# A change to a kernel

A Trainium2 kernel in raw Bass. Each change is traced through the code before it is run; then its result is given, and at the end why.

## The inputs

The reference program's inputs, by name, type and shape:

~~~text
x: float32 [8, 128, 256]
ctx_1024: float32 [8, 128, 128]
g_xattn: float32 [1]
g_ffn: float32 [1]
L0_xattn_Wq: float32 [256, 256]
L0_xattn_bq: float32 [256]
L0_xattn_Wk: float32 [128, 256]
L0_xattn_bk: float32 [256]
L0_xattn_Wv: float32 [128, 256]
L0_xattn_bv: float32 [256]
L0_xattn_Wkv_dca: float32 [128, 512]
L0_xattn_bkv_dca: float32 [512]
L0_xattn_qn_w: float32 [16]
L0_xattn_qn_b: float32 [16]
L0_xattn_kn_w: float32 [16]
L0_xattn_kn_b: float32 [16]
L0_xattn_kn_dca_w: float32 [16]
L0_xattn_kn_dca_b: float32 [16]
L0_xattn_Wo: float32 [256, 256]
L0_xattn_bo: float32 [256]
L0_ffn_W_up: float32 [1024, 256]
L0_ffn_b_up: float32 [1024]
L0_ffn_W_down: float32 [128, 1024]
L0_ffn_b_down: float32 [128]
L0_ffn_W_q: float32 [1024, 128]
L0_ffn_keys: float32 [8, 45, 2, 64]
L0_ffn_down_embed: float32 [2048, 128]
L0_ffn_up_embed: float32 [2048, 256]
~~~

## The kernel

This version passes the check below. Parts that the changes do not touch are left out, as marked.

~~~python
from contextlib import ExitStack
import concourse.bass as bass
from concourse import mybir
def gated_xattn_peer_kernel(
    nc: bass.Bass,
    x: bass.AP,
    x_t: bass.AP,
    y_t: bass.AP,
    gates: bass.AP,
    w_q: bass.AP,
    b_q: bass.AP,
    w_kv: bass.AP,
    b_kv: bass.AP,
    ln_wb: bass.AP,
    w_o: bass.AP,
    b_o: bass.AP,
    w_up_t: bass.AP,
    b_up: bass.AP,
    w_down_t: bass.AP,
    b_down: bass.AP,
    w_ret: bass.AP,
    keys_t: bass.AP,
# ... lines 23 to 26 left out
):
# ... lines 28 to 31 left out
    ALU = mybir.AluOpType
    ACT = mybir.ActivationFunctionType
    X = mybir.AxisListType.X
    P = 128
    B, S, D = x.shape
    DY, KEYS = y_t.shape[1:]
    DCA = 16
    MAIN = KEYS - DCA
    H, HD = 16, D // 16
    G = D // P
    HG = H // G
    DC = w_up_t.shape[1]
    NC = DC // P
    NK = keys_t.shape[2]
    NH, K = 8, 8
    HK = NH * K
    NE = 2048
    EC = NE // P
    PAIRS = P // 2
    QP = 16
    EPS_X, EPS_QK = 1e-5, 1e-6
    SCALE = HD ** -0.5
    ctx = ExitStack()
    with ctx:
        def sb(name, shape, dt=f32):
            return ctx.enter_context(nc.sbuf_tensor(name, shape, dt))
        def ps(name, shape, dt=f32):
            return ctx.enter_context(nc.psum_tensor(name, shape, dt))
        def sem(name):
            return ctx.enter_context(nc.semaphore(name))
# ... lines 62 to 65 left out
        mean_w = sb("mean_w", [P, P])
        iota_p = sb("iota_p", [P, 1])
        iota8 = sb("iota8", [P, K, 2 * HK], bf16)
        iota_hi = sb("iota_hi", [P, 2 * EC, PAIRS], bf16)
        iota_lo = sb("iota_lo", [P, P, PAIRS], bf16)
        minus_half = sb("minus_half", [P, B])
        bq_t = sb("bq_t", [P, D])
        bkv_sb = sb("bkv_sb", [2, 2 * D])
        side_rows = sb("side_rows", [2, P])
        wb = sb("wb", [P, 6])
        bo_t = sb("bo_t", [P, D])
        gate_in = sb("gate_in", [P, 2])
        gate = sb("gate", [P, 2])
        half_gate = sb("half_gate", [P, 1])
# ... lines 80 to 87 left out
        means = sb("means", [P, 6, H])
# ... lines 89 to 92 left out
        def heads_area(i, h):
            return area[:, i * H * P:(i + 1) * H * P].rearrange("p (h c) -> p h c", h=h)
        def mask_area(i, a):
            return area[:, i * PAIRS * P // 2:(i + 1) * PAIRS * P // 2].bitcast(bf16).rearrange("p (a b) -> p a b", a=a)
# ... lines 97 to 100 left out
        SUM = HD
# ... lines 102 to 105 left out
        wq_sb = area2[:, 0:512].rearrange("p (g n) -> p g n", g=G)
        wkv_sb = area2[:, 512:1536].rearrange("p (a n) -> p a n", a=2)
        wo_sb = area2[:, 1536:2048].rearrange("p (g n) -> p g n", g=G)
        qk = area2[:, 2048:2560].rearrange("p (h d) -> p h d", d=HD)
# ... lines 110 to 118 left out
        xrstd = sb("xrstd", [P, B])
        x_tile = area5[:, 0:D].rearrange("p (g c) -> p g c", g=G)
# ... lines 121 to 123 left out
        y_main = area5[:, 4 * D:4 * D + P]
        y_dca = area5[:, 4 * D + P:4 * D + 2 * P]
# ... lines 126 to 178 left out
        bank = [ps(f"bank{i}", [P, 512]) for i in range(4)]
        wide = ps("wide", [P, 2048])
        bank += [wide[:, i * 512:(i + 1) * 512] for i in range(4)]
        bank = [b[:, :] for b in bank]
        made = {}
        def s(name):
            if name not in made:
                made[name] = ctx.enter_context(nc.semaphore(name))
            return made[name]
        def reuse(eng, name, count):
            if not isinstance(count, int) or count > 0:
                eng.wait_ge(s(name), count)
        def wait_apart(eng, name):
            eng.sem_inc(s(name), 1)
        class Chain:
            def __init__(self, eng, name):
                self.eng, self.sem, self.base, self.n = eng, s(name), 0, 0
            def link(self, ins, meanwhile=None):
                self.n += 1
                ins.then_inc(self.sem, 1)
                if meanwhile:
                    meanwhile()
                self.eng.wait_ge(self.sem, self.base + self.n)
        def steps(eng, body, ahead, chain=None, behind=0, first=None, before={}):
            def step(t):
                if t in before:
                    before[t]()
                n0 = chain.n if chain else 0
                body(t)
                return chain.n - n0 if chain else 0
# ... lines 209 to 220 left out
        def at(t, *which):
            return isinstance(t, int) and t in which
        def there(t):
            return not isinstance(t, int) or 0 <= t < B
# ... lines 225 to 230 left out
        gather_bank = lambda t: (5, 6, 7, 4) if at(t, B - 1) else (5, 6, 7, 5)
        scatter_bank = lambda t: (0, 1, 3, 0) if at(t, B - 2) else (5, 6, 7, 5)
        block = ctx.enter_context(nc.Block())
        @block.sync
        def _(sp):
            def load_tile(t):
                reuse(sp, "kv_ps", t)
                sp.dma_start(x_tile[:, :, :], x_t[bass.ds(t, 1)].rearrange("a p g n -> (a p) g n")).then_inc(s("tile_in"), 16)
                sp.dma_start(y_main[:, 0:MAIN], y_t[bass.ds(t, 1), :, 0:MAIN].rearrange("a p n -> (a p) n")).then_inc(s("tile_in"), 16)
                sp.dma_start(y_dca[:, MAIN:P], y_t[bass.ds(t, 1), :, MAIN:P].rearrange("a p n -> (a p) n")).then_inc(s("tile_in"), 16)
            sp.dma_start(wq_sb[:, :, :], w_q.rearrange("(g p) n -> p g n", p=P)).then_inc(s("wqkv_in"), 16)
            sp.dma_start(wkv_sb[:, :, :], w_kv.rearrange("a p n -> p a n")).then_inc(s("wqkv_in"), 16)
            sp.dma_start(bq_t[:, :], b_q.unsqueeze(0).broadcast_to([P, D])).then_inc(s("wqkv_in"), 16)
            sp.dma_start(bkv_sb[:, :], b_kv).then_inc(s("wqkv_in"), 16)
            sp.dma_start(x1[:, :, :], x.rearrange("b p n -> p b n")).then_inc(s("x_in"), 16)
            sp.wait_ge(s("y_zero"), 2)
            load_tile(0)
            sp.dma_start(gate_in[:, :], gates.unsqueeze(0).broadcast_to([P, 2])).then_inc(s("gate_in"), 16)
            sp.dma_start(bo_t[:, :], b_o.unsqueeze(0).broadcast_to([P, D])).then_inc(s("gate_in"), 16)
            sp.dma_start(wb[:, :], ln_wb).then_inc(s("wb_in"), 16)
            sp.dma_start(wret_sb[:, :, :], w_ret.rearrange("(c p) n -> p c n", p=P)).then_inc(s("ret_in"), 16)
            sp.dma_start(keys_sb[:, :, :], keys_t).then_inc(s("ret_in"), 16)
            load_tile(1)
            sp.dma_start(wo_sb[:, :, :], w_o.rearrange("(g p) n -> p g n", p=P)).then_inc(s("wo_in"), 16)
            load_tile(2)
            sp.dma_start(wup_sb[:, :, :], w_up_t.rearrange("(g p) n -> p g n", p=P)).then_inc(s("ffn_in"), 16)
            sp.dma_start(bup_sb[:, :], b_up).then_inc(s("ffn_in"), 16)
            sp.dma_start(wdown_sb[:, :, :], w_down_t.rearrange("(c p) n -> p c n", p=P)).then_inc(s("ffn_in"), 16)
            sp.dma_start(bdown_sb[:, :], b_down).then_inc(s("ffn_in"), 16)
            load_tile(3)
            sp.dma_start(down_sb[:, :, :], down_t.rearrange("p (c r) -> p c r", r=P)).then_inc(s("experts_in"), 16)
            load_tile(4)
            sp.dma_start(up_sb[:, :, :], up.rearrange("(c r) n -> r c n", r=P)).then_inc(s("experts_in"), 16)
            with sp.Fori(5, B) as t:
                load_tile(t)
            def spread_lo(t):
                row = lo_scratch[bass.ds(t, 1)]
                sp.wait_ge(s("lo_ready"), t + 1)
                for side in range(2):
                    sp.dma_start(row[:, :, side, :].rearrange("a j k -> (a j) k"),
                                 lo_bf[side * PAIRS:(side + 1) * PAIRS, :]).then_inc(s("lo_stored"), 16)
                sp.wait_ge(s("lo_stored"), (t + 1) * 32)
                reuse(sp, "pick_r_ready", t)
                sp.dma_start(lo_all[:, :, :].rearrange("p a b -> p (a b)"),
                             row.rearrange("a j s k -> a (j s k)").broadcast_to([P, PAIRS * P])).then_inc(s("lo_all_in"), 16)
            def store(t):
                sp.wait_ge(s("y_ready"), t + 1)
                sp.dma_start(out[bass.ds(t, 1)].rearrange("a p n -> (a p) n"), y_out[:, :]).then_inc(s("y_stored"), 16)
            def experts(t):
                if there(t + 2):
                    spread_lo(t + 2)
                if there(t):
                    store(t)
            steps(sp, experts, 2)
            sp.wait_ge(s("y_stored"), 16 * B)
        @block.gpsimd
        def _(pool):
            chain = Chain(pool, "pool_step")
            link = chain.link
            pool.memset(y_main[:, :], 0.0).then_inc(s("y_zero"), 1)
            pool.memset(y_dca[:, :], 0.0).then_inc(s("y_zero"), 1)
            link(pool.memset(minus_half[:, :], -0.5))
            link(pool.memset(ident[:, :], 0.0))
            pool.affine_select(out=ident[:, :], in_=ident[:, :], compare_op=ALU.not_equal, fill=1.0, base=0,
                               pattern=[[-1, P]], channel_multiplier=1).then_inc(s("ident_ready"), 1)
            link(pool.memset(head_mask[:, :], 1.0))
            link(pool.affine_select(out=head_mask[:, :], in_=head_mask[:, :], compare_op=ALU.is_ge, fill=0.0,
                                    base=0, pattern=[[-HD, HG]], channel_multiplier=1))
            link(pool.affine_select(out=head_mask[:, :], in_=head_mask[:, :], compare_op=ALU.is_ge, fill=0.0,
                                    base=HD - 1, pattern=[[HD, HG]], channel_multiplier=-1))
            link(pool.memset(side_mask[:, :], 1.0))
            link(pool.affine_select(out=side_mask[:, 0:1], in_=side_mask[:, 0:1], compare_op=ALU.is_ge, fill=0.0,
                                    base=MAIN - 1, pattern=[[0, 1]], channel_multiplier=-1))
            pool.affine_select(out=side_mask[:, 1:2], in_=side_mask[:, 1:2], compare_op=ALU.is_ge, fill=0.0,
                               base=-MAIN, pattern=[[0, 1]], channel_multiplier=1).then_inc(s("side_mask_ready"), 1)
            pool.memset(mean_w[:, :], 1.0 / D).then_inc(s("mean_w_ready"), 1)
            link(pool.memset(side_rows[:, :], 1.0))
            link(pool.affine_select(out=side_rows[:, :], in_=side_rows[:, :], compare_op=ALU.is_ge, fill=0.0,
                                    base=0, pattern=[[1, P]], channel_multiplier=-MAIN))
            pool.affine_select(out=side_rows[:, :], in_=side_rows[:, :], compare_op=ALU.is_ge, fill=0.0,
                               base=MAIN - 1, pattern=[[-1, P]], channel_multiplier=P).then_inc(s("side_rows_ready"), 1)
            pool.wait_ge(s("xvar_ready"), 1)
            pool.tensor_tensor(xrstd[:, 0:1], xvar[:, 0:1], minus_half[:, 0:1], ALU.pow).then_inc(s("xrstd_ready"), 1)
            pool.wait_ge(s("xvar_ready"), 2)
            pool.tensor_tensor(xrstd[:, 1:B], xvar[:, 1:B], minus_half[:, 1:B], ALU.pow).then_inc(s("xrstd_ready"), 1)
            pool.wait_ge(s("bo_ready"), 1)
            pool.tensor_tensor(x1[:, :, :], x1[:, :, :], bo_t[:, :].unsqueeze(1).broadcast_to([P, B, D]), ALU.add).then_inc(s("x1_ready"), 1)
            pool.iota(iota_p[:, :], pattern=[[0, 1]], base=0, channel_multiplier=1, allow_small_or_imprecise_dtypes=True)
            pool.iota(iota8[:, :, :], pattern=[[1, K], [0, 2 * HK]], base=0, channel_multiplier=0, allow_small_or_imprecise_dtypes=True)
            pool.iota(iota_hi[:, :, :], pattern=[[1, 2 * EC], [0, PAIRS]], base=0, channel_multiplier=0,
                      allow_small_or_imprecise_dtypes=True).then_inc(s("iota_ready"), 1)
            def iota_quarter(quarter):
                rows = slice(quarter * P // 4, (quarter + 1) * P // 4)
                pool.iota(iota_lo[:, rows, :], pattern=[[1, P // 4], [0, PAIRS]], base=quarter * P // 4, channel_multiplier=0,
                          allow_small_or_imprecise_dtypes=True).then_inc(s("iota_ready"), 1)
            def diagonals(t):
                pool.wait_ge(s("k_t_ready"), 2 * (t + 1))
                for g in range(G):
                    reuse(pool, "scores_ready", G * t + (g + 1 - G))
                    pool.tensor_tensor(k_diag[:, g, :, :], k_t[:, g, :].unsqueeze(1).broadcast_to([P, HG, P]),
                                       head_mask[:, :].unsqueeze(2).broadcast_to([P, HG, P]), ALU.mult).then_inc(s("k_diag_ready"), 1)
            def rstd_x1(t):
                pool.wait_ge(s("var1_ready"), t + 1)
                reuse(pool, "xn1_ready", t)
                link(pool.tensor_tensor(rstd1[:, :], var1[:, :], minus_half[:, 0:1], ALU.pow))
                wait_apart(pool, "pool_passed")
                pool.tensor_scalar(shift1[:, :], mv1[:, 0:1], rstd1[:, 0:1], -1.0, ALU.mult, ALU.mult).then_inc(s("rstd1_ready"), 1)
            def attention(t):
                if there(t - 1):
                    rstd_x1(t - 1)
                if there(t + 1):
                    diagonals(t + 1)
                for quarter, step in enumerate((0, 1, B - 2, B - 1)):
                    if at(t, step):
                        iota_quarter(quarter)
            steps(pool, attention, 2, chain, behind=1)
        @block.scalar
        def _(act):
            act.wait_ge(s("gate_in"), 32)
            act.activation(gate[:, :], gate_in[:, :], ACT.Tanh).then_inc(s("gate_ready"), 1)
            act.wait_ge(s("wb_in"), 16)
            def take_kv(t):
                act.wait_ge(s("kv_ps"), t + 1)
                reuse(act, "qkn_ready", t)
                act.activation(qk[:, H:2 * H, :].rearrange("p h d -> p (h d)"), bank[2][:, 0:D], ACT.Copy).then_inc(s("k_ready"), 1)
                for side in range(2):
                    act.activation(v_ext[:, bass.ds(t, 1), :, side, 0:HD].rearrange("p b h d -> p (b h) d"),
                                   bank[2][:, D:2 * D].rearrange("p (h d) -> p h d", d=HD), ACT.Copy,
                                   scale=side_mask[:, side:side + 1]).then_inc(s("v_ready"), 1)
            def squares(t):
                act.wait_ge(s("q_ready"), t + 1)
                act.wait_ge(s("k_ready"), t + 1)
                reuse(act, "qk_ss_ready", t)
                act.activation(qk_sq[:, :, :], qk[:, :, :], ACT.Square).then_inc(s("qk_sq_ready"), 1)
            def take_qk(t):
                tq = bank[3][:, 0:D].rearrange("p (g c) -> p g c", c=P)
                tk = bank[3][:, D:2 * D].rearrange("p (g c) -> p g c", c=P)
                act.wait_ge(s("qk_t_ps"), t + 1)
                reuse(act, "scores_ready", G * t)
                act.activation(q_t[:, :, :], tq, ACT.Identity, scale=wb[:, 0:1], bias=wb[:, 1:2]).then_inc(s("q_t_ready"), 1)
                reuse(act, "k_diag_ready", G * t)
                act.activation(k_t[:, :, 0:MAIN], tk[:, :, 0:MAIN], ACT.Identity, scale=wb[:, 2:3], bias=wb[:, 3:4]).then_inc(s("k_t_ready"), 1)
                act.activation(k_t[:, :, MAIN:P], tk[:, :, MAIN:P], ACT.Identity, scale=wb[:, 4:5], bias=wb[:, 5:6]).then_inc(s("k_t_ready"), 1)
            def exps(t, g):
                hs = slice(g * HG, (g + 1) * HG)
                act.wait_ge(s("shifted_ready"), G * t + g + 1)
                reuse(act, "prob_t_ps", G * t + (g + 1 - G))
                act.activation(prob[:, hs, :], shifted[:, hs, :], ACT.Exp, scale=SCALE).then_inc(s("prob_ready"), 1)
            def take_prob(t, g):
                hs = slice(g * HG, (g + 1) * HG)
                act.wait_ge(s("prob_t_ps"), G * t + g + 1)
                reuse(act, "pv_ps", G * t + (g + 1 - G))
                act.activation(prob_t[:, hs, :].rearrange("p h c -> p (h c)"), wide[:, g * HG * P:(g + 1) * HG * P],
                               ACT.Copy).then_inc(s("prob_t_ready"), 1)
            def take_ctx(t):
                act.wait_ge(s("ctx_t_ps"), t + 1)
                reuse(act, "attn_ps", t)
                act.activation(ctx_t[:, :, :].rearrange("p g c -> p (g c)"), bank[3][:, 0:D], ACT.Copy).then_inc(s("ctx_t_ready"), 1)
            def norm_x1(t):
                act.wait_ge(s("rstd1_ready"), t + 1)
                reuse(act, "xn1_t_ps", t)
                act.activation(xn1[:, :].unsqueeze(1), x1[:, bass.ds(t, 1), :], ACT.Identity, scale=rstd1[:, 0:1],
                               bias=shift1[:, 0:1]).then_inc(s("xn1_ready"), 1)
            def take_xn1(t):
                act.wait_ge(s("xn1_t_ps"), t + 1)
                act.activation(xn1_t[:, :, bass.ds(t * P, P)], bank[xn1_bank(t)][:, 0:D].rearrange("p (g c) -> p g c", c=P),
                               ACT.Copy).then_inc(s("xn1_t_ready"), 1)
            def attention(t):
                if there(t):
                    exps(t, 1)
                if there(t + 1):
                    take_qk(t + 1)
                if there(t):
                    take_prob(t, 0)
                if there(t - 1):
                    norm_x1(t - 1)
                if there(t + 2):
                    take_kv(t + 2)
                    squares(t + 2)
                if there(t):
                    take_prob(t, 1)
                if at(t, B - 1):
                    silu_up(0, 0)
                    silu_up(0, 1)
                if at(t, B - 1):
                    take_hp(0)
                if there(t - 1) and not at(t, B):
                    take_xn1(t - 1)
                if there(t + 1):
                    exps(t + 1, 0)
                if there(t):
                    take_ctx(t)
            def take_simw():
                act.wait_ge(s("simw_ps"), 2)
                for side in range(2):
                    for odd in range(2):
                        act.activation(simw[:, side * NH * NK:(side + 1) * NH * NK].rearrange("p (h o k) -> p h o k", o=2, k=NK)[:, :, odd, :],
                                       bank[4 + side + 2 * odd][:, 0:NH // 2 * NK].rearrange("p (h k) -> p h k", k=NK), ACT.Copy).then_inc(s("simw_ready"), 1)
            def silu_up(t, half):
                if half == 0 and at(t, 0):
                    act.wait_ge(s("ffn_in"), 64)
                reuse(act, "down_ps", t)
                act.wait_ge(s("up_ps"), 2 * t + half + 1)
                for c in range(NC // 2):
                    i = half * NC // 2 + c
                    last = act.activation(h_t[:, i, :], bank[up_bank(t)[half]][:, c * P:(c + 1) * P], ACT.Silu, bias=bup_sb[:, i:i + 1])
                last.then_inc(s("h_t_ready"), 1)
            def take_hp(t):
                act.wait_ge(s("down_ps"), t + 1)
                act.activation(hp_t[:, bass.ds(t * P, P)], bank[down_bank(t)][:, 0:P], ACT.Identity, bias=bdown_sb[:, 0:1]).then_inc(s("hp_ready"), 1)
                reuse(act, "sim_ps", t)
                act.activation(hp[:, :], bank[down_bank(t)][:, 0:P], ACT.Identity, bias=bdown_sb[:, 0:1]).then_inc(s("hp_ready"), 1)
            def part_z(t, part, q):
# ... lines 444 to 447 left out
                act.activation(z_part[:, part, :, 4 * q:4 * q + 4].rearrange("p t c -> p c t"),
                               bank[z_bank[q]].rearrange("p (c t) -> p c t", t=P),
                               ACT.Copy).then_inc(s(("z_top_ready", "z_mid_ready", "z_low_ready")[part]), 1)
            def exp_best(t):
                act.wait_ge(s("bshift_ready"), t + 1)
                reuse(act, "by_token_ready", t)
                act.activation(bexp[:, :, :], bshift[:, :, :], ACT.Exp).then_inc(s("bexp_ready"), 1)
# ... lines 455 to 463 left out
            def tanh_act(t):
                act.wait_ge(s("act_in_ready"), t + 1)
                reuse(act, "wt_hi_ready", t)
                act.activation(act_tanh[:, :], act_in[:, :], ACT.Tanh, scale=0.5).then_inc(s("act_tanh_ready"), 1)
# ... lines 468 to 521 left out
            steps(act, attention, 2, behind=1, before={-1: take_simw})
            steps(act, experts, 2, first=-1)
        @block.vector
        def _(dve):
            chain = Chain(dve, "dve_step")
            link = chain.link
            dve.wait_ge(s("wqkv_in"), 64)
            tensors = [wq_sb[:, 0, :], wq_sb[:, 1, :], wkv_sb[:, 0, 0:D], wkv_sb[:, 1, 0:D], bq_t[:, :], bkv_sb[:, 0:D]]
            tensors = [a.rearrange("p (h d) -> p h d", d=HD) for a in tensors]
            for i, a in enumerate(tensors):
                last = dve.tensor_reduce(means[0:a.shape[0], i, :], a, X, ALU.add)
            link(last)
            for i, a in enumerate(tensors):
                last = dve.tensor_scalar(means[0:a.shape[0], i, :], means[0:a.shape[0], i, :], 1.0 / HD, None, ALU.mult)
            link(last)
            for i, a in enumerate(tensors):
                last = dve.tensor_tensor(a, a, means[0:a.shape[0], i, :].unsqueeze(2).broadcast_to([a.shape[0], H, HD]), ALU.subtract)
            last.then_inc(s("wqk_ready"), 1)
            dve.wait_ge(s("x_in"), 16)
            def stats_x(tiles):
                for t in tiles:
                    last = dve.bn_stats(xstat[:, t, :], x1[:, t, :])
                link(last)
                for t in tiles:
                    last = dve.bn_aggr(xmv[:, t, :], xstat[:, t, :])
                link(last)
                cols = slice(tiles[0], tiles[-1] + 1)
                dve.tensor_scalar(xvar[:, cols], xmv[:, cols, 1], EPS_X, None, ALU.add).then_inc(s("xvar_ready"), 1)
            stats_x(range(1))
            dve.wait_ge(s("mean_ps"), 1)
            for g in range(G):
                last = dve.tensor_tensor(wq_sb[:, g, :], wq_sb[:, g, :], bank[0][:, 0:D], ALU.subtract)
            last.then_inc(s("wq_ready"), 1)
            stats_x(range(1, B))
            dve.wait_ge(s("side_mask_ready"), 1)
            link(dve.tensor_copy(v_ext[:, :, :, :, SUM].rearrange("p b h s -> p (b h) s"), side_mask[:, :].unsqueeze(1).broadcast_to([P, B * H, 2])))
            dve.wait_ge(s("gate_ready"), 1)
            dve.wait_ge(s("ident_ready"), 1)
            dve.tensor_scalar(minus_ident[:, :], ident[:, :], -1.0, None, ALU.mult).then_inc(s("minus_ident_ready"), 1)
            dve.tensor_scalar(half_gate[:, :], gate[:, 1:2], 0.5, None, ALU.mult)
            dve.tensor_scalar(bo_t[:, :], bo_t[:, :], gate[:, 0:1], None, ALU.mult).then_inc(s("bo_ready"), 1)
            def bias_q(t):
                dve.wait_ge(s("q_ps"), t + 1)
                if at(t, 0, 1):
                    dve.wait_ge(s("xrstd_ready"), t + 1)
                reuse(dve, "qkn_ready", t)
                dve.scalar_tensor_tensor(qk[:, 0:H, :].rearrange("p h d -> p (h d)"), bank[1][:, 0:D], xrstd[:, bass.ds(t, 1)], bq_t[:, :],
                                         ALU.mult, ALU.add).then_inc(s("q_ready"), 1)
            def var_qk(t):
                dve.wait_ge(s("qk_sq_ready"), t + 1)
                dve.tensor_reduce(qk_ss[:, :], qk_sq[:, :, :], X, ALU.add).then_inc(s("qk_ss_ready"), 1)
                dve.wait_ge(s("qk_ss_ready"), t + 1)
                link(dve.tensor_scalar(qk_var[:, :], qk_ss[:, :], 1.0 / HD, EPS_QK, ALU.mult, ALU.add))
                link(dve.tensor_scalar(qk_bits[:, :], qk_var[:, :].bitcast(i32), 1, None, ALU.arith_shift_right))
                link(dve.tensor_scalar(root[:, :].bitcast(i32), qk_bits[:, :], -1.0, float(0x5F3759DF), ALU.mult, ALU.add))
                for _ in range(3):
                    link(dve.scalar_tensor_tensor(root_sq[:, :], root[:, :], -0.5, root[:, :], ALU.mult, ALU.mult))
                    link(dve.tensor_tensor(root_err[:, :], root_sq[:, :], qk_var[:, :], ALU.mult))
                    link(dve.scalar_tensor_tensor(root[:, :], root_err[:, :], 1.5, root[:, :], ALU.add, ALU.mult))
            def norm_qk(t):
                reuse(dve, "qk_t_ps", t)
                dve.tensor_tensor(qkn[:, :, :], qk[:, :, :], root[:, :].unsqueeze(2).broadcast_to([P, 2 * H, HD]),
                                  ALU.mult).then_inc(s("qkn_ready"), 1)
            def softmax_shift(t, g):
                hs = slice(g * HG, (g + 1) * HG)
                sc = wide[:, g * HG * P:(g + 1) * HG * P].rearrange("p (h k) -> p h k", k=KEYS)
                dve.wait_ge(s("scores_ready"), G * t + g + 1)
                for side, c0, c1 in sides:
                    last = dve.tensor_reduce(smax[:, side, hs], sc[:, :, c0:c1], X, ALU.max)
                link(last)
                reuse(dve, "prob_ready", G * t + (g + 1 - G))
                for side, c0, c1 in sides:
                    last = dve.tensor_tensor(shifted[:, hs, c0:c1], sc[:, :, c0:c1],
                                             smax[:, side, hs].unsqueeze(2).broadcast_to([P, HG, c1 - c0]), ALU.subtract)
                last.then_inc(s("shifted_ready"), 1)
            def take_context(t):
                pv = [bank[1 + g][:, 0:HG * 2 * (HD + 1)].rearrange("p (h s d) -> p h s d", h=HG, s=2) for g in range(G)]
                for g in range(G):
                    dve.wait_ge(s("pv_ps"), G * t + g + 1)
                    last = dve.reciprocal(rsum[:, g * HG:(g + 1) * HG, :], pv[g][:, :, :, SUM])
                link(last)
                for g in range(G):
                    hs = slice(g * HG, (g + 1) * HG)
                    reuse(dve, "ctx_ready", t)
                    last = dve.tensor_tensor(ctx_part[:, hs, :, :], pv[g][:, :, :, 0:HD],
                                             rsum[:, hs, :].unsqueeze(3).broadcast_to([P, HG, 2, HD]), ALU.mult)
                last.then_inc(s("pv_read"), 1)
                dve.wait_ge(s("pv_read"), t + 1)
                reuse(dve, "ctx_t_ps", t)
                dve.tensor_tensor(ctx_sb[:, :].rearrange("p (h d) -> p h d", d=HD), ctx_part[:, :, 0, :], ctx_part[:, :, 1, :],
                                  ALU.add).then_inc(s("ctx_ready"), 1)
            def residual(t):
                row = x1[:, bass.ds(t, 1), :]
                if at(t, 0):
                    dve.wait_ge(s("x1_ready"), 1)
                dve.wait_ge(s("attn_ps"), t + 1)
                dve.scalar_tensor_tensor(row, bank[0][:, 0:D].unsqueeze(1), gate[:, 0:1], row, ALU.mult, ALU.add).then_inc(s("x1_done"), 1)
                dve.wait_ge(s("x1_done"), t + 1)
                wait_apart(dve, "dve_passed")
                link(dve.bn_stats(stat1[:, :], row.rearrange("p a n -> p (a n)")))
                wait_apart(dve, "dve_passed")
                link(dve.bn_aggr(mv1[:, :], stat1[:, :]))
                reuse(dve, "rstd1_ready", t)
                dve.tensor_scalar(var1[:, :], mv1[:, 1:2], EPS_X, None, ALU.add).then_inc(s("var1_ready"), 1)
            def attention(t):
                if there(t):
                    softmax_shift(t, 1)
                if there(t - 1):
                    residual(t - 1)
                if there(t + 2):
                    bias_q(t + 2)
                    var_qk(t + 2)
                    norm_qk(t + 2)
                if there(t + 1):
                    softmax_shift(t + 1, 0)
                if there(t):
                    take_context(t)
            def top_keys(t):
                dve.wait_ge(s("sim_ps"), t + 1)
                wait_apart(dve, "dve_passed")
                sims = [bank[sim_bank(t)[side]][:, h * NK:(h + 1) * NK] for side in range(2) for h in range(NH)]
                for i, sim in enumerate(sims):
                    last = dve.max(top_v[:, i, :], sim)
                link(last)
                wait_apart(dve, "dve_passed")
                for i, sim in enumerate(sims):
                    last = dve.max_index(top_i[:, i, :], top_v[:, i, :], sim)
                last.then_inc(s("top_ready"), 1)
                dve.tensor_tensor(sums[:, :, :, :], top_v[:, 0:NH, :].unsqueeze(3).broadcast_to([P, NH, K, K]),
                                  top_v[:, NH:2 * NH, :].unsqueeze(2).broadcast_to([P, NH, K, K]), ALU.add)
                dve.wait_ge(s("top_ready"), t + 1)
                link(dve.tensor_copy(top_f[:, :, :], top_i[:, :, :].rearrange("p g a -> p a g")))
                wait_apart(dve, "dve_passed")
            def top_experts(t):
                for h in range(NH):
                    last = dve.max(best[:, h, :], sums[:, h, :, :].rearrange("p a b -> p (a b)"))
                link(last)
                dve.tensor_tensor(bshift[:, :, :], best[:, :, :], best[:, :, 0:1].broadcast_to([P, NH, K]), ALU.subtract).then_inc(s("bshift_ready"), 1)
                for h in range(NH):
                    last = dve.max_index(pick[:, h, :], best[:, h, :], sums[:, h, :, :].rearrange("p a b -> p (a b)"))
# ... lines 662 to 669 left out
                def sum_exps():
                    dve.wait_ge(s("bexp_ready"), t + 1)
                    dve.tensor_reduce(bsum[:, :], bexp[:, :, :], X, ALU.add)
                def invert_sums():
                    dve.reciprocal(brec[:, :], bsum[:, :])
# ... lines 675 to 694 left out
            def mask_rows(t):
                dve.wait_ge(s("lo_all_in"), 16 * (t + 1))
                reuse(dve, "z_sel_ps", 4 * t)
                dve.tensor_scalar(pick_r[:, :, :], lo_all[:, :, :], iota_p[:, 0:1], None, ALU.is_equal).then_inc(s("pick_r_ready"), 1)
            def mask_hi(t):
                dve.wait_ge(s("by_k_ready"), 4 * (t + 1))
                reuse(dve, "wt_hi_ready", t)
                dve.tensor_tensor(pick_hi[:, :, :], lo_hi_k[:, 1:2, :].broadcast_to([P, 2 * EC, PAIRS]), iota_hi[:, :, :],
                                  ALU.is_equal).then_inc(s("pick_hi_ready"), 1)
# ... lines 704 to 763 left out
            def first_top_keys():
                dve.wait_ge(s("ctx_t_ps"), B)
                top_keys(0)
# ... lines 767 to 769 left out
            steps(dve, experts, 2, chain, first=-1)
        @block.tensor
        def _(pe):
            mm = pe.matmul
            def transpose(to, what):
                return pe.transpose(to, what, ident[:, :])
            def qkv(t):
                pe.wait_ge(s("tile_in"), 48 * (t + 1))
                reuse(pe, "v_ready", 2 * t)
                reuse(pe, "q_ready", t)
                reuse(pe, "pv_read", t - 2)
                for g in range(G):
                    last = mm(bank[1][:, 0:D], x_tile[:, g, :], wq_sb[:, g, :], start=g == 0, stop=g == G - 1)
                last.then_inc(s("q_ps"), 1)
                for i in range(2):
                    cols = slice(i * D, (i + 1) * D)
                    mm(bank[2][:, cols], y_main[:, :], wkv_sb[:, 0, cols], start=True, stop=False)
                    mm(bank[2][:, cols], y_dca[:, :], wkv_sb[:, 1, cols], start=False, stop=False)
                    last = mm(bank[2][:, cols], side_rows[:, :], bkv_sb[:, cols], start=False, stop=True)
                last.then_inc(s("kv_ps"), 1)
            def turn_qk(t):
                flat = qkn[:, :, :].rearrange("p h d -> p (h d)")
                pe.wait_ge(s("qkn_ready"), t + 1)
                reuse(pe, "ctx_t_ready", t - 1)
                reuse(pe, "k_t_ready", 2 * t)
                for i in range(2 * G):
                    last = transpose(bank[3][:, i * P:(i + 1) * P], flat[:, i * P:(i + 1) * P])
                last.then_inc(s("qk_t_ps"), 1)
            def scores(t, g):
                pe.wait_ge(s("q_t_ready"), t + 1)
                if at(t, 0):
                    pe.wait_ge(s("simw_ready"), 4)
                pe.wait_ge(s("k_diag_ready"), G * t + g + 1)
                reuse(pe, "prob_t_ready", G * t + (g + 1 - G))
                for half in range(2):
                    last = mm(bank[4 + 2 * g + half], q_t[:, g, :],
                              k_diag[:, g, half * HG // 2:(half + 1) * HG // 2, :].rearrange("p h c -> p (h c)"), start=True, stop=True)
                last.then_inc(s("scores_ready"), 1)
            def turn_prob(t, g):
                pe.wait_ge(s("prob_ready"), G * t + g + 1)
                for h in range(g * HG, (g + 1) * HG):
                    last = transpose(wide[:, h * P:(h + 1) * P], prob[:, h, :])
                last.then_inc(s("prob_t_ps"), 1)
            def context(t):
                pe.wait_ge(s("q_ready"), min(t + 3, B) if isinstance(t, int) else t + 3)
                pe.wait_ge(s("v_ready"), 2 * min(t + 3, B) if isinstance(t, int) else 2 * (t + 3))
                for g in range(G):
                    pe.wait_ge(s("prob_t_ready"), G * t + g + 1)
                    for h in range(HG):
                        last = mm(bank[1 + g][:, h * 2 * (HD + 1):(h + 1) * 2 * (HD + 1)], prob_t[:, g * HG + h, :],
                                  v_ext[:, bass.ds(t, 1), g * HG + h, :, :].rearrange("p b s d -> p (b s d)"), start=True, stop=True)
                    last.then_inc(s("pv_ps"), 1)
            def turn_ctx(t):
                pe.wait_ge(s("ctx_ready"), t + 1)
                pe.wait_ge(s("k_t_ready"), 2 * min(t + 2, B) if isinstance(t, int) else 2 * (t + 2))
                reuse(pe, "xn1_t_ready", t)
                for g in range(G):
                    last = transpose(bank[3][:, g * P:(g + 1) * P], ctx_sb[:, g * P:(g + 1) * P])
                last.then_inc(s("ctx_t_ps"), 1)
            def project(t):
                if at(t, 0):
                    pe.wait_ge(s("wo_in"), 16)
                pe.wait_ge(s("ctx_t_ready"), t + 1)
                reuse(pe, "x1_done", t)
                for g in range(G):
                    last = mm(bank[0][:, 0:D], ctx_t[:, g, :], wo_sb[:, g, :], start=g == 0, stop=g == G - 1)
                last.then_inc(s("attn_ps"), 1)
            def turn_xn1(t):
                pe.wait_ge(s("xn1_ready"), t + 1)
                pe.wait_ge(s("k_t_ready"), 2 * min(t + 3, B) if isinstance(t, int) else 2 * (t + 3))
                pe.wait_ge(s("ctx_t_ready"), t + 1)
                if at(t, B - 1):
                    pe.wait_ge(s("x1_done"), B)
                for g in range(G):
                    last = transpose(bank[xn1_bank(t)][:, g * P:(g + 1) * P], xn1[:, g * P:(g + 1) * P])
                last.then_inc(s("xn1_t_ps"), 1)
            def attention(t):
                if at(t, -1, 0):
                    qkv(t + 2)
                if there(t + 1):
                    turn_qk(t + 1)
                if there(t):
                    turn_prob(t, 0)
                if there(t + 2) and not at(t, -1, 0):
                    qkv(t + 2)
                if there(t):
                    turn_prob(t, 1)
                if at(t, B - 1):
                    layer_up(0)
                if there(t - 1) and not at(t, B):
                    turn_xn1(t - 1)
                if there(t + 1):
                    scores(t + 1, 0)
                if at(t, B - 1):
                    layer_down(0)
                if there(t):
                    context(t)
                if there(t + 1):
                    scores(t + 1, 1)
                if at(t, B - 1):
                    similarities(0)
                if there(t):
                    turn_ctx(t)
                    project(t)
            pe.wait_ge(s("ident_ready"), 1)
            pe.wait_ge(s("wqk_ready"), 1)
            pe.wait_ge(s("mean_w_ready"), 1)
            for g in range(G):
                last = mm(bank[0][:, 0:D], mean_w[:, :], wq_sb[:, g, :], start=g == 0, stop=g == G - 1)
            last.then_inc(s("mean_ps"), 1)
            def fold_keys():
                pe.wait_ge(s("ret_in"), 32)
                for i in range(2 * NH):
                    rows = slice(i % 2 * (P // 2), (i % 2 + 1) * (P // 2))
                    h = i % NH // 2
                    last = mm(bank[4 + i // NH + i % 2 * 2][:, h * NK:(h + 1) * NK], wret_sb[rows, i // 2, :], keys_sb[rows, i // 2, :], start=True, stop=True)
                    if i >= 2 * NH - 2:
                        last.then_inc(s("simw_ps"), 1)
            def layer_up(t):
                if at(t, 0):
                    pe.wait_ge(s("ffn_in"), 64)
                    pe.wait_ge(s("xn1_t_ready"), 1)
                    pe.wait_ge(s("pv_read"), B - 1)
                if at(t, 1):
                    pe.wait_ge(s("ctx_t_ready"), B)
                reuse(pe, "z_low_ready", 4 * (t - 1))
                for half in range(2):
                    if half == 1 and at(t, 1):
                        pe.wait_ge(s("top_ready"), 1)
                    for c in range(NC // 2):
                        i = half * NC // 2 + c
                        for d in range(G):
                            last = mm(bank[up_bank(t)[half]][:, c * P:(c + 1) * P], wup_sb[:, d, i * P:(i + 1) * P], xn1_t[:, d, bass.ds(t * P, P)],
                                      start=d == 0, stop=d == G - 1)
                    last.then_inc(s("up_ps"), 1)
            def layer_down(t):
                pe.wait_ge(s("h_t_ready"), 2 * (t + 1))
                if at(t, 0):
                    pe.wait_ge(s("x1_done"), B - 1)
                reuse(pe, "by_k_ready", 4 * (t - 1))
                reuse(pe, "y_ready", t - 2)
                for c in range(NC):
                    last = mm(bank[down_bank(t)][:, 0:P], wdown_sb[:, c, :], h_t[:, c, :], start=c == 0, stop=c == NC - 1)
                last.then_inc(s("down_ps"), 1)
            def similarities(t):
                pe.wait_ge(s("hp_ready"), 2 * (t + 1))
                if at(t, 1):
                    pe.wait_ge(s("xn1_t_ready"), B)
                reuse(pe, "top_ready", t)
                for side in range(2):
                    last = mm(bank[sim_bank(t)[side]][:, 0:NH * NK], hp[:, :], simw[:, side * NH * NK:(side + 1) * NH * NK], start=True, stop=True)
                last.then_inc(s("sim_ps"), 1)
# ... lines 922 to 932 left out
            def take_off(t, part, q):
                pe.wait_ge(s(("z_top_ready", "z_mid_ready")[part]), 4 * t + q + 1)
                mm(bank[z_bank[q]].rearrange("p (c t) -> p c t", t=P), minus_ident[:, :], z_part[:, part, :, 4 * q:4 * q + 4].rearrange("p t c -> p c t"),
                   start=False, stop=True, skip_group_check=True).then_inc(s(("z_rest_ps", "z_low_ps")[part]), 1)
# ... lines 937 to 1029 left out
def kernel(**inputs):
# ... lines 1031 to 1035 left out
    D, H, HD, P, DCA = 256, 16, 16, 128, 16
    def heads_apart(w):
        return w.reshape(*w.shape[:-1], H, 2, HD).swapaxes(-3, -2).reshape(*w.shape[:-1], 2 * D)
# ... lines 1039 to 1041 left out
    laid = {
# ... lines 1043 to 1050 left out
        "ln_wb": np.stack([np.tile(v, P // HD) for v in xn], 1),
# ... lines 1052 to 1064 left out
    for name, v in laid.items():
        v = np.ascontiguousarray(v)
        arrays[name] = v
        args.append(nc.dram_tensor(name, v.shape, _mybir.dt.from_np(v.dtype), kind="ExternalInput").ap())
    scratch = nc.dram_tensor("lo_scratch", (8, 64, 2, 64), _mybir.dt.bfloat16, kind="Internal").ap()
    out = nc.dram_tensor("out", (8, P, D), _mybir.dt.float32, kind="ExternalOutput").ap()
# ... lines 1071 to 1074 left out
~~~

## The check

Each version is built for the chip and then run in the instruction-level simulator with its race detector on. The run must end, and the outputs must be finite and agree with the reference within bounds. A version can fail by a data race, a semaphore race, a deadlock, NaN or inf, wrong values, a read of memory that it has not written, or a refusal by the build. The simulator fills memory that was never written with NaN and refuses most reads of bytes that still belong to an earlier tile. The race detector takes semaphore waits and drains, with what follows from them, as order. Queue order serves between TensorE's matmuls and transposes, except in the row-tile case below; on another engine it does not order a compute instruction's write after an earlier compute instruction's read, whatever the distance. It also counts as data races, when nothing orders them, two engines on one PSUM bank and 32-partition quadrant, reads included; two matmuls from different row tiles of one tiling mode into one bank and quadrant; and two Pool instructions in which different Q7 cores both read or both write the same 16 partitions, the cores being counted from each operand's start partition. A wait on an engine's compute instruction covers its earlier compute instructions. Most reads of SBUF or PSUM bytes last written under another tensor's name are refused, padding included.

## Change 1, to the kernel above

~~~diff
--- before.py
+++ after.py
@@ -69,8 +69,8 @@
         iota_hi = sb("iota_hi", [P, 2 * EC, PAIRS], bf16)
         iota_lo = sb("iota_lo", [P, P, PAIRS], bf16)
         minus_half = sb("minus_half", [P, B])
-        bq_t = sb("bq_t", [P, D])
-        bkv_sb = sb("bkv_sb", [2, 2 * D])
+        bqk = sb("bqk", [P, 2 * D])
+        bv_sb = sb("bv_sb", [2, D])
         side_rows = sb("side_rows", [2, P])
         wb = sb("wb", [P, 6])
         bo_t = sb("bo_t", [P, D])
@@ -234,14 +234,16 @@
         @block.sync
         def _(sp):
             def load_tile(t):
-                reuse(sp, "kv_ps", t)
+                reuse(sp, "v_ps", t)
                 sp.dma_start(x_tile[:, :, :], x_t[bass.ds(t, 1)].rearrange("a p g n -> (a p) g n")).then_inc(s("tile_in"), 16)
                 sp.dma_start(y_main[:, 0:MAIN], y_t[bass.ds(t, 1), :, 0:MAIN].rearrange("a p n -> (a p) n")).then_inc(s("tile_in"), 16)
                 sp.dma_start(y_dca[:, MAIN:P], y_t[bass.ds(t, 1), :, MAIN:P].rearrange("a p n -> (a p) n")).then_inc(s("tile_in"), 16)
             sp.dma_start(wq_sb[:, :, :], w_q.rearrange("(g p) n -> p g n", p=P)).then_inc(s("wqkv_in"), 16)
             sp.dma_start(wkv_sb[:, :, :], w_kv.rearrange("a p n -> p a n")).then_inc(s("wqkv_in"), 16)
-            sp.dma_start(bq_t[:, :], b_q.unsqueeze(0).broadcast_to([P, D])).then_inc(s("wqkv_in"), 16)
-            sp.dma_start(bkv_sb[:, :], b_kv).then_inc(s("wqkv_in"), 16)
+            sp.dma_start(bqk[:, 0:D], b_q.unsqueeze(0).broadcast_to([P, D])).then_inc(s("wqkv_in"), 16)
+            sp.dma_start(bqk[0:MAIN, D:2 * D], b_kv[0:1, 0:D].broadcast_to([MAIN, D])).then_inc(s("wqkv_in"), 16)
+            sp.dma_start(bqk[MAIN:P, D:2 * D], b_kv[1:2, 0:D].broadcast_to([DCA, D])).then_inc(s("wqkv_in"), 16)
+            sp.dma_start(bv_sb[:, :], b_kv[:, D:2 * D]).then_inc(s("bv_in"), 16)
             sp.dma_start(x1[:, :, :], x.rearrange("b p n -> p b n")).then_inc(s("x_in"), 16)
             sp.wait_ge(s("y_zero"), 2)
             load_tile(0)
@@ -349,17 +351,16 @@
             act.wait_ge(s("gate_in"), 32)
             act.activation(gate[:, :], gate_in[:, :], ACT.Tanh).then_inc(s("gate_ready"), 1)
             act.wait_ge(s("wb_in"), 16)
-            def take_kv(t):
-                act.wait_ge(s("kv_ps"), t + 1)
-                reuse(act, "qkn_ready", t)
-                act.activation(qk[:, H:2 * H, :].rearrange("p h d -> p (h d)"), bank[2][:, 0:D], ACT.Copy).then_inc(s("k_ready"), 1)
+            def take_v(t):
+                act.wait_ge(s("v_ps"), t + 1)
+                if at(t, 0):
+                    act.wait_ge(s("side_mask_ready"), 1)
                 for side in range(2):
                     act.activation(v_ext[:, bass.ds(t, 1), :, side, 0:HD].rearrange("p b h d -> p (b h) d"),
-                                   bank[2][:, D:2 * D].rearrange("p (h d) -> p h d", d=HD), ACT.Copy,
+                                   bank[2][:, 0:D].rearrange("p (h d) -> p h d", d=HD), ACT.Copy,
                                    scale=side_mask[:, side:side + 1]).then_inc(s("v_ready"), 1)
             def squares(t):
-                act.wait_ge(s("q_ready"), t + 1)
-                act.wait_ge(s("k_ready"), t + 1)
+                act.wait_ge(s("qk_ready"), t + 1)
                 reuse(act, "qk_ss_ready", t)
                 act.activation(qk_sq[:, :, :], qk[:, :, :], ACT.Square).then_inc(s("qk_sq_ready"), 1)
             def take_qk(t):
@@ -396,30 +397,29 @@
                 act.activation(xn1_t[:, :, bass.ds(t * P, P)], bank[xn1_bank(t)][:, 0:D].rearrange("p (g c) -> p g c", c=P),
                                ACT.Copy).then_inc(s("xn1_t_ready"), 1)
             def attention(t):
+                if there(t - 1):
+                    take_ctx(t - 1)
                 if there(t):
                     exps(t, 1)
+                if there(t + 2):
+                    squares(t + 2)
                 if there(t + 1):
                     take_qk(t + 1)
                 if there(t):
                     take_prob(t, 0)
+                    take_prob(t, 1)
                 if there(t - 1):
                     norm_x1(t - 1)
                 if there(t + 2):
-                    take_kv(t + 2)
-                    squares(t + 2)
-                if there(t):
-                    take_prob(t, 1)
+                    take_v(t + 2)
                 if at(t, B - 1):
                     silu_up(0, 0)
                     silu_up(0, 1)
-                if at(t, B - 1):
                     take_hp(0)
+                if there(t + 1):
+                    exps(t + 1, 0)
                 if there(t - 1) and not at(t, B):
                     take_xn1(t - 1)
-                if there(t + 1):
-                    exps(t + 1, 0)
-                if there(t):
-                    take_ctx(t)
             def take_simw():
                 act.wait_ge(s("simw_ps"), 2)
                 for side in range(2):
@@ -525,17 +525,15 @@
         def _(dve):
             chain = Chain(dve, "dve_step")
             link = chain.link
-            dve.wait_ge(s("wqkv_in"), 64)
-            tensors = [wq_sb[:, 0, :], wq_sb[:, 1, :], wkv_sb[:, 0, 0:D], wkv_sb[:, 1, 0:D], bq_t[:, :], bkv_sb[:, 0:D]]
+            dve.wait_ge(s("wqkv_in"), 80)
+            tensors = [wq_sb[:, 0, :], wq_sb[:, 1, :], wkv_sb[:, 0, 0:D], wkv_sb[:, 1, 0:D], bqk[:, 0:D], bqk[:, D:2 * D]]
             tensors = [a.rearrange("p (h d) -> p h d", d=HD) for a in tensors]
             for i, a in enumerate(tensors):
-                last = dve.tensor_reduce(means[0:a.shape[0], i, :], a, X, ALU.add)
+                last = dve.tensor_reduce(means[:, i, :], a, X, ALU.add)
             link(last)
+            link(dve.tensor_scalar(means[:, :, :], means[:, :, :], 1.0 / HD, None, ALU.mult))
             for i, a in enumerate(tensors):
-                last = dve.tensor_scalar(means[0:a.shape[0], i, :], means[0:a.shape[0], i, :], 1.0 / HD, None, ALU.mult)
-            link(last)
-            for i, a in enumerate(tensors):
-                last = dve.tensor_tensor(a, a, means[0:a.shape[0], i, :].unsqueeze(2).broadcast_to([a.shape[0], H, HD]), ALU.subtract)
+                last = dve.tensor_tensor(a, a, means[:, i, :].unsqueeze(2).broadcast_to([P, H, HD]), ALU.subtract)
             last.then_inc(s("wqk_ready"), 1)
             dve.wait_ge(s("x_in"), 16)
             def stats_x(tiles):
@@ -560,13 +558,15 @@
             dve.tensor_scalar(minus_ident[:, :], ident[:, :], -1.0, None, ALU.mult).then_inc(s("minus_ident_ready"), 1)
             dve.tensor_scalar(half_gate[:, :], gate[:, 1:2], 0.5, None, ALU.mult)
             dve.tensor_scalar(bo_t[:, :], bo_t[:, :], gate[:, 0:1], None, ALU.mult).then_inc(s("bo_ready"), 1)
-            def bias_q(t):
-                dve.wait_ge(s("q_ps"), t + 1)
+            def bias_qk(t):
+                dve.wait_ge(s("qk_ps"), t + 1)
                 if at(t, 0, 1):
                     dve.wait_ge(s("xrstd_ready"), t + 1)
                 reuse(dve, "qkn_ready", t)
-                dve.scalar_tensor_tensor(qk[:, 0:H, :].rearrange("p h d -> p (h d)"), bank[1][:, 0:D], xrstd[:, bass.ds(t, 1)], bq_t[:, :],
-                                         ALU.mult, ALU.add).then_inc(s("q_ready"), 1)
+                dve.scalar_tensor_tensor(qk[:, 0:H, :].rearrange("p h d -> p (h d)"), bank[1][:, 0:D], xrstd[:, bass.ds(t, 1)], bqk[:, 0:D],
+                                         ALU.mult, ALU.add)
+                dve.tensor_tensor(qk[:, H:2 * H, :].rearrange("p h d -> p (h d)"), bank[1][:, D:2 * D], bqk[:, D:2 * D],
+                                  ALU.add).then_inc(s("qk_ready"), 1)
             def var_qk(t):
                 dve.wait_ge(s("qk_sq_ready"), t + 1)
                 dve.tensor_reduce(qk_ss[:, :], qk_sq[:, :, :], X, ALU.add).then_inc(s("qk_ss_ready"), 1)
@@ -624,18 +624,19 @@
                 reuse(dve, "rstd1_ready", t)
                 dve.tensor_scalar(var1[:, :], mv1[:, 1:2], EPS_X, None, ALU.add).then_inc(s("var1_ready"), 1)
             def attention(t):
-                if there(t):
-                    softmax_shift(t, 1)
+                if there(t + 2):
+                    bias_qk(t + 2)
                 if there(t - 1):
                     residual(t - 1)
                 if there(t + 2):
-                    bias_q(t + 2)
                     var_qk(t + 2)
                     norm_qk(t + 2)
                 if there(t + 1):
                     softmax_shift(t + 1, 0)
                 if there(t):
                     take_context(t)
+                if there(t + 1):
+                    softmax_shift(t + 1, 1)
             def top_keys(t):
                 dve.wait_ge(s("sim_ps"), t + 1)
                 wait_apart(dve, "dve_passed")
@@ -773,20 +774,21 @@
             mm = pe.matmul
             def transpose(to, what):
                 return pe.transpose(to, what, ident[:, :])
-            def qkv(t):
+            def queries_keys(t):
                 pe.wait_ge(s("tile_in"), 48 * (t + 1))
-                reuse(pe, "v_ready", 2 * t)
-                reuse(pe, "q_ready", t)
+                reuse(pe, "qk_ready", t)
                 reuse(pe, "pv_read", t - 2)
                 for g in range(G):
-                    last = mm(bank[1][:, 0:D], x_tile[:, g, :], wq_sb[:, g, :], start=g == 0, stop=g == G - 1)
-                last.then_inc(s("q_ps"), 1)
-                for i in range(2):
-                    cols = slice(i * D, (i + 1) * D)
-                    mm(bank[2][:, cols], y_main[:, :], wkv_sb[:, 0, cols], start=True, stop=False)
-                    mm(bank[2][:, cols], y_dca[:, :], wkv_sb[:, 1, cols], start=False, stop=False)
-                    last = mm(bank[2][:, cols], side_rows[:, :], bkv_sb[:, cols], start=False, stop=True)
-                last.then_inc(s("kv_ps"), 1)
+                    mm(bank[1][:, 0:D], x_tile[:, g, :], wq_sb[:, g, :], start=g == 0, stop=g == G - 1)
+                mm(bank[1][:, D:2 * D], y_main[:, :], wkv_sb[:, 0, 0:D], start=True, stop=False)
+                mm(bank[1][:, D:2 * D], y_dca[:, :], wkv_sb[:, 1, 0:D], start=False, stop=True).then_inc(s("qk_ps"), 1)
+            def values(t):
+                if at(t, 0):
+                    pe.wait_ge(s("bv_in"), 16)
+                reuse(pe, "v_ready", 2 * t)
+                mm(bank[2][:, 0:D], y_main[:, :], wkv_sb[:, 0, D:2 * D], start=True, stop=False)
+                mm(bank[2][:, 0:D], y_dca[:, :], wkv_sb[:, 1, D:2 * D], start=False, stop=False)
+                mm(bank[2][:, 0:D], side_rows[:, :], bv_sb[:, :], start=False, stop=True).then_inc(s("v_ps"), 1)
             def turn_qk(t):
                 flat = qkn[:, :, :].rearrange("p h d -> p (h d)")
                 pe.wait_ge(s("qkn_ready"), t + 1)
@@ -811,7 +813,7 @@
                     last = transpose(wide[:, h * P:(h + 1) * P], prob[:, h, :])
                 last.then_inc(s("prob_t_ps"), 1)
             def context(t):
-                pe.wait_ge(s("q_ready"), min(t + 3, B) if isinstance(t, int) else t + 3)
+                pe.wait_ge(s("qk_ready"), min(t + 3, B) if isinstance(t, int) else t + 3)
                 pe.wait_ge(s("v_ready"), 2 * min(t + 3, B) if isinstance(t, int) else 2 * (t + 3))
                 for g in range(G):
                     pe.wait_ge(s("prob_t_ready"), G * t + g + 1)
@@ -844,39 +846,32 @@
                     last = transpose(bank[xn1_bank(t)][:, g * P:(g + 1) * P], xn1[:, g * P:(g + 1) * P])
                 last.then_inc(s("xn1_t_ps"), 1)
             def attention(t):
-                if at(t, -1, 0):
-                    qkv(t + 2)
+                if there(t + 2):
+                    queries_keys(t + 2)
+                if there(t - 1):
+                    project(t - 1)
                 if there(t + 1):
                     turn_qk(t + 1)
                 if there(t):
                     turn_prob(t, 0)
-                if there(t + 2) and not at(t, -1, 0):
-                    qkv(t + 2)
-                if there(t):
                     turn_prob(t, 1)
+                if there(t + 2):
+                    values(t + 2)
+                if there(t + 1):
+                    scores(t + 1, 0)
                 if at(t, B - 1):
                     layer_up(0)
+                    layer_down(0)
+                if there(t):
+                    context(t)
+                if at(t, B - 1):
+                    similarities(0)
                 if there(t - 1) and not at(t, B):
                     turn_xn1(t - 1)
                 if there(t + 1):
-                    scores(t + 1, 0)
-                if at(t, B - 1):
-                    layer_down(0)
-                if there(t):
-                    context(t)
-                if there(t + 1):
                     scores(t + 1, 1)
-                if at(t, B - 1):
-                    similarities(0)
                 if there(t):
                     turn_ctx(t)
-                    project(t)
-            pe.wait_ge(s("ident_ready"), 1)
-            pe.wait_ge(s("wqk_ready"), 1)
-            pe.wait_ge(s("mean_w_ready"), 1)
-            for g in range(G):
-                last = mm(bank[0][:, 0:D], mean_w[:, :], wq_sb[:, g, :], start=g == 0, stop=g == G - 1)
-            last.then_inc(s("mean_ps"), 1)
             def fold_keys():
                 pe.wait_ge(s("ret_in"), 32)
                 for i in range(2 * NH):
~~~

### Trace

1. Hunks in order.
   - Allocation: `bq_t` and `bkv_sb` go, `bqk` [128, 512] and `bv_sb` [2, 256] come.
   - SP: `load_tile` reuses on `v_ps`. Three DMAs go to `bqk`, on `wqkv_in`. One goes to `bv_sb`, on `bv_in`.
   - ACT: `take_kv` becomes `take_v` (bank 2, columns 0:256). `squares` waits on `qk_ready`. The order inside `attention` changes, and `take_ctx` moves to the next step.
   - DVE prologue: wait of 80, full-height `means`, one scaling instruction.
   - DVE loop: `bias_qk` writes both halves of `qk` from bank 1, and `attention` is reordered.
   - PE: `qkv` splits into `queries_keys` (bank 1) and `values` (bank 2). `context` waits on `qk_ready`. `attention` is reordered.
   - PE prologue: three waits and the `mean_w` matmuls with `last.then_inc(s("mean_ps"), 1)` are removed.

2. `wqkv_in` counts. The increments are wq, wkv, `bqk[:, 0:D]`, `bqk[0:MAIN, D:2*D]` and `bqk[MAIN:P, D:2*D]`: 5 × 16 = 80. DVE waits for 80, the full total, so all five transfers have landed. The last two cover partitions 0:112 and 112:128, so all 128 rows of the key bias are written before DVE reduces them.

3. `bv_sb`. `b_kv[:, D:2*D]` is [2, 256]. One DMA increments `bv_in` to 16, and `values(0)` waits for 16. The values half was never centred before, so leaving it out of `tensors` keeps its meaning. Closed.

4. `means`. Its declared shape is [128, 6, 16] and all six slots now have 128 partitions. The chain is linked after the reductions and after the scaling. The Trainium skill's VectorE page says a same-engine read-after-write needs a semaphore, and both links provide one. Closed.

5. Key bias arithmetic. The old path added `side_rows.T @ bkv_sb`, which is row 0 for tokens below 112 and row 1 from 112 on. The new `bqk[:, D:2*D]` holds exactly those rows, and `tensor_tensor` adds them to `bank[1][:, D:2*D]`. One input is in PSUM and one in SBUF, which is legal for VectorE. The values agree.

6. Bank 1 accumulation. The query group runs first with start and stop, then the key group opens with `start=True` in the same bank. Does that clear spoil the query group? The Trainium skill's PSUM page says a first matmul clears written bits over the bank and not the data. The query group is already closed, so its sums stay.

7. Banks 1 and 2 against `context`.
   - At step t=1, `queries_keys(3)` waits `qk_ready` ≥ 3 and `pv_read` ≥ 1, so the context of tile 0 has been read.
   - `values(3)` follows on the same PE queue, behind that same `pv_read` wait, and waits `v_ready` ≥ 6 itself.
   - `context(1)` waits `qk_ready` ≥ 4 and `v_ready` ≥ 8, so tile 3 has left both banks.
   - At t=7, `min(10, 8)` gives 8 and 16, both reached. Closed.

8. Could the reordered loop itself form a cycle?
   - Middle step t=3: ACT `take_ctx(2)` needs `ctx_t_ps` 3, produced by PE `turn_ctx(2)` at the end of step 2. PE `project(2)` then needs `ctx_t_ready` 3, and DVE `residual(2)` needs `attn_ps` 3.
   - ACT `squares(5)` needs `qk_ready` 6, from DVE `bias_qk(5)`, which needs `qk_ps` 6, issued first by PE.
   - PE `turn_qk(4)` needs `qkn_ready` 5, from step 2. All of these point backwards.
   - Step t=7: `layer_down(0)` waits `x1_done` ≥ 7, met by `residual(6)`, fed by `project(6)` earlier in the same PE step. `layer_up(0)` waits `pv_read` ≥ 7, met by `take_context(6)` in step 6.
   - No cycle is found in the printed order. The left-out `steps` body decides the exact trips, and the printed calls alone do not.

9. The removed PE prologue. The waits that went were `ident_ready` ≥ 1, `wqk_ready` ≥ 1 and `mean_w_ready` ≥ 1. The work that went was two matmuls of `mean_w` against `wq_sb[:, g, :]` into `bank[0][:, 0:D]`, and the increment of `mean_ps`. Are these lines added again anywhere in the diff? The `+` lines of the PE hunks hold only `queries_keys`, `values`, the `qk_ready` wait in `context` and the new `attention` body. None names `mean_w` or `mean_ps`.

10. Who still waits on `mean_ps`? The diff's DVE prologue hunk ends at `def stats_x(tiles):`, and the next DVE hunk begins after the v_ext copy. Between them these lines stay: `stats_x(range(1))`, `dve.wait_ge(s("mean_ps"), 1)`, then the subtraction of `bank[0][:, 0:D]` from `wq_sb`, with `last.then_inc(s("wq_ready"), 1)`. `s("mean_ps")` creates a semaphore at 0. The only printed increment was the removed one, and no hunk touches a left-out region to add another. The wait needs 1 and sees 0.

11. Consequences. DVE stops before `stats_x(range(1, B))`.
    - `xvar_ready` stays at 1, and Pool stops at `pool.wait_ge(s("xvar_ready"), 2)`.
    - `bo_ready` and `wq_ready` are never raised, `bias_qk(0)` never runs, and `qk_ready` stays 0.
    - ACT stops no later than `squares(0)`, whose `qk_ready` ≥ 1 cannot come.
    - SP stops at the latest in `spread_lo(0)` or `store(0)`.

    The run cannot end.

12. Might a race be reported before the hang? With `wqk_ready` no longer waited on in print, `queries_keys(0)` could read `wq_sb` and `wkv_sb` while DVE centres them. The printed code also shows no wait on `wq_ready`, although the passing version needed PE ordered after that write of `wq_sb`, so that wait must sit in a left-out line. If it stands ahead of the first `queries_keys`, PE blocks there and reads nothing early: `wq_ready` comes later on DVE than the centring and would cover it. `ident` is likewise covered, since DVE waits on `ident_ready` before `qkn_ready` can ever rise. A race first is possible only if that wait is not where it must have been.

13. Weighing. The biases, bank moves and reorderings hold in the printed lines. The fault is the lost producer of `mean_ps`, whose consumer remains. It holds on every schedule and comes in the prologue, so the forecast is a hang, with a race on the weights as a distant second.

Verdict before the run: it deadlocks (chance of passing: 2 in 100).

### Result

The version deadlocked.

~~~text
DeadlockException: Deadlock detected!
simulate(): machine quiescent with 25 timeline(s) still parked — deadlock:
  core 0 I-1912: parked on SemWait { wait: SyncWait { sync_type: semaphore, id: 183, ant_name: Some("wq_ready"), wait_mode: sem_ge_imm, wait_value: Some(1), wait_reg: None }, receive_overhead_ns: 12 }
  core 0 I-204: parked on SemWait { wait: SyncWait { sync_type: semaphore, id: 123, ant_name: Some("xvar_ready"), wait_mode: sem_ge_imm, wait_value: Some(2), wait_reg: None }, receive_overhead_ns: 35 }
  core 0 I-293: parked on SemWait { wait: SyncWait { sync_type: semaphore, id: 136, ant_name: Some("qk_ready"), wait_mode: sem_ge_imm, wait_value: Some(1), wait_reg: None }, receive_overhead_ns: 8 }
  core 0 I-69: parked on SemWait { wait: SyncWait { sync_type: semaphore, id: 108, ant_name: Some("v_ps"), wait_mode: sem_ge_imm, wait_value: Some(1), wait_reg: None }, receive_overhead_ns: 0 }
[cut]
~~~

## Trying a fix

Steps 9 to 11 found it: the message's `wq_ready` wait of 1, `xvar_ready` of 2 and `qk_ready` of 1 starve behind the lost `mean_ps`; the list is cut. A repair must supply the mean matmuls behind their three waits, in PE's prologue, where DVE's unchanged subtraction expects them.

~~~diff
--- before.py
+++ after.py
@@ -873,4 +873,10 @@
                 if there(t):
                     turn_ctx(t)
+            pe.wait_ge(s("ident_ready"), 1)
+            pe.wait_ge(s("wqk_ready"), 1)
+            pe.wait_ge(s("mean_w_ready"), 1)
+            for g in range(G):
+                last = mm(bank[0][:, 0:D], mean_w[:, :], wq_sb[:, g, :], start=g == 0, stop=g == G - 1)
+            last.then_inc(s("mean_ps"), 1)
             def fold_keys():
                 pe.wait_ge(s("ret_in"), 32)
~~~

The matmuls raise `mean_ps` to 1, so DVE can centre `wq_sb`, raise `wq_ready` and finish its prologue. Their wait on `wqk_ready` keeps them behind the first centring. Bank 0 is next written by `project(0)`, far later. The main risk is hidden so far: `project(t - 1)` needs a PE step at `t` equal to `B`, and a literal step 1 for `wo_in`, both set by left-out lines that likely allow them. Chance of passing: 85 in 100.

The patched version passed the check.

The pass confirms that the restored matmuls and `mean_ps` increment let the run end, and that the forecast's two risks, a PE step at `B` and a literal step 1, did not come true; for both the try guessed at left-out lines. The patch cures the fault and keeps the change's moves and reorderings. No hunk was run alone, so none is proven separately; the patched version was not run on a chip.

## Why change 1 failed

The rule, from the check's need that the run end and from the code: a wait for 1 on a semaphore that starts at 0 needs an increment that can execute. Before the change PE's own prologue supplied it, behind `wqk_ready`, together with the `bank[0][:, 0:D]` that DVE subtracts.

A chip would hang too (not run): the Trainium skill's page on debugging hangs lists unsatisfiable semaphore waits as a usual cause.

The trace in hindsight. The forecast was right; steps 9 and 10 decided it. The message's `v_ps` wait of 1 is the printed `reuse(sp, "v_ps", t)` in `load_tile(1)`, which lies within step 11's bound for SP. Step 12 inferred a left-out wait on `wq_ready`; the message shows that such a wait exists, and the deadlock was reported, not a race. Step 8 left the trips of `steps` open; the patched version passes with the same reordering, so the simulator met no cycle there.

To carry over. When a hunk deletes lines that increment a semaphore, search every engine for a wait on it that remains, and check that the increments left can still run and reach the count it waits for.
